# A change to a kernel

A Trainium2 kernel in raw Bass. Each change is traced through the code before it is run; then its result is given, and at the end why.

## The inputs

From the reference program:

~~~python
kernel_name = 'mk_decoder_preln_d1_seqx_r4_2eb16f'
~~~

The reference program's inputs, by name, type and shape:

~~~text
x: float32 [4, 512, 1024]
ctx_1024: float32 [4, 64, 256]
mask_SxS2_ff0: float32 [512, 64]
L0_attn_Wq: float32 [1024, 1024]
L0_attn_bq: float32 [1024]
L0_attn_Wk: float32 [512, 1024]
L0_attn_bk: float32 [512]
L0_attn_Wv: float32 [512, 1024]
L0_attn_bv: float32 [512]
L0_ffn_gate_q: int32 [3584, 1024]
L0_ffn_gate_absmax: float32 [57344]
L0_ffn_up_q: int32 [3584, 1024]
L0_ffn_up_absmax: float32 [57344]
L0_ffn_down_q: int32 [1024, 3584]
L0_ffn_down_absmax: float32 [57344]
~~~

## The kernel

This version passes the check below. Parts that the changes do not touch are left out, as marked.

~~~python
import math
import numpy as np
import concourse.bass as bass
from concourse import mybir
from collections import namedtuple
from contextlib import ExitStack
FP32 = mybir.dt.float32
FP16 = mybir.dt.float16
BF16 = mybir.dt.bfloat16
INT32 = mybir.dt.int32
ALU = mybir.AluOpType
ACT = mybir.ActivationFunctionType
AX_X = mybir.AxisListType.X
B, T, C = 4, 512, 1024
H, KV, D = 32, 16, 32
TC, KVX = 64, 8
M = 3584
P = 128
CT = C // P
QT = T // P
RT = B * QT
UNITS = KV // 4
PAIRS = 4
# ... lines 24 to 28 left out
W_SCALE = 256.0
# ... lines 30 to 32 left out
SELF_SCALE = 1.0 / math.sqrt(H)
# ... lines 34 to 47 left out
class Memory:
    def __init__(self, nc, ctx):
# ... lines 50 to 79 left out
        self.px_last = values.rearrange("p b n -> p (b n)")[:, 0:2 * HALF].rearrange("p (b n) -> p b n", b=2)
# ... lines 81 to 85 left out
        self.ident_b = sb("ident_b", [P, P], BF16)
        self.mask_qk = sb("mask_qk", [P, P], BF16)
# ... lines 88 to 99 left out
        self.p32 = sb("p32", [P, 3, HALF], FP32)
# ... lines 101 to 104 left out
        self.ps = ctx.enter_context(nc.psum_tensor("ps", [P, 8, HALF], FP32))
        self.bank = [self.ps[:, i, :] for i in range(8)]
        units = [self.x_unit[:, n, :, :, :].rearrange("p q a r -> p (q a r)") for n in range(2)]
        self.last_row = [self.x_row[:, 0, :]] + units + [self.x_row[:, 1, :]]
        self.feed_homes(arena)
    def feed_homes(self, arena):
# ... lines 111 to 136 left out
        self.line_first, self.line = held + [p_l[1][:, 0:HALF]], held + [self.p32[:, 2, :]]
        self.quarter_first = pieces(p_h[0], HALF) + pieces(p_h[1], HALF)
        self.quarter = pieces(xT[:, block:2 * block].bitcast(FP32), HALF)
        self.w_sum_first, self.w_sum = pieces(p_l[0], HALF), [self.p32[:, n, :] for n in range(2)]
# ... lines 141 to 151 left out
class Feed:
# ... lines 153 to 158 left out
    SET = 4
# ... lines 160 to 167 left out
    SUM_SLOT = {M2: 0, M1: 1, M6: 0, M5: 1, M7: 0}
    DIRECT = {M4: 1, M3: 2}
    PRODUCTS = (M2, M1, M3, M6, M4, M5, M7)
    POS = {m: n for n, m in enumerate(PRODUCTS)}
    DRAWN = (2, 3, 0, 1, 4, 5, 6, 7)
    PS_LINE = 6
    def __init__(self, nc, ctx, t, dram):
        def sb(name, shape, dt):
            return ctx.enter_context(nc.sbuf_tensor(name, shape, dt))
        def sem(name):
            return ctx.enter_context(nc.semaphore(name))
        self.nc, self.t, self.dram = nc, t, dram
# ... lines 180 to 185 stand in the diff
        self.pair_root = sem("pair_root")
        self.pair_xn = sem("pair_xn")
        self.pair_turned = sem("pair_turned")
        self.x_copied = sem("fx_copied")
        self.x_summed = sem("fx_summed")
        self.x_high = sem("fx_high")
        self.x_low = sem("fx_low")
        self.codes_loaded = [sem(f"codes_loaded{i}") for i in range(2)]
        self.scales_loaded = [sem(f"scales_loaded{i}") for i in range(2)]
        self.lined = sem("lined")
        self.lut = sem("lut")
        self.scaled = sem("scaled")
# ... lines 198 to 203 left out
    def row(self, j, which):
        if j < self.SET:
            return (self.t.row_a, self.t.row_b)[which]
        return self.t.last_row[j % 4] if which else self.t.xn[:, j % 2, :]
    def held(self, j, n):
        return self.t.copies[:, n, :]
    def x_sum(self, j, n):
        return self.t.sums[j // self.SET][n]
    def x_part(self, j, m, half):
        if j < self.SET:
            return self.t.fx0[m][:, half, :, P * j:P * j + P]
        return self.t.fx1[:, j - self.SET, m, half, :, :]
    def x_of(self, nb, m, half, c):
        return self.t.fx1[:, :, m, half, c, :] if nb else self.t.fx0[m][:, half, c, :]
    def turned_banks(self, j):
        return (2, 3) if j < 6 else (4, 5)
    def load_pair(self, sp, j):
        if j % self.SET:
            at = j - 1 if j < self.SET else j - 2
            if at >= 0 and (j < self.SET or at >= self.SET):
                sp.wait_ge(self.pair_turned, 4 * at + 4)
# ... lines 225 to 236 stand in the diff
            dve.wait_ge(self.pair_stat, base + 2)
            self.nc.vector.bn_aggr(self.mean_var[:, j % 2, which, :], self.stats[:, which, :, :])\
                .then_inc(self.pair_stat, 1)
# ... lines 240 to 258 stand in the diff
            if j > 0:
                pe.wait_ge(self.x_summed, 5 * j)
        else:
            pe.wait_ge(self.x_summed, 5 * j + 1)
            pe.wait_ge(self.x_copied, 2 * j + 2)
        for dst, (which, half) in zip(self.turned_banks(j), (((0, 0), (1, 1)), ((1, 0), (0, 1)))[phase]):
            for c in range(self.KT):
                at = P * (self.KT * half + c)
                mm = self.nc.tensor.transpose(self.t.bank[dst][:, P * c:P * c + P], self.row(j, which)[:, at:at + P],
                                              self.t.ident[:, :])
            mm.then_inc(self.pair_turned, 1)
    def copy_turned(self, act, j, n):
        act.wait_ge(self.pair_turned, 4 * j + n + 1)
        if j >= 1:
            act.wait_ge(self.x_summed, 5 * j)
            act.wait_ge(self.x_low, 7 * (j - 1) + n + 1)
        self.nc.scalar.activation(self.held(j, n), self.t.bank[self.turned_banks(j)[n]], ACT.Copy)\
            .then_inc(self.x_copied, 1)
    def sum_turned(self, dve, j, n):
        first, second = [self.t.bank[at] for at in self.turned_banks(j)]
# ... lines 279 to 282 left out
        if j % self.SET:
            dve.wait_ge(self.x_low, 7 * (j - 1) + n + 3)
        self.nc.vector.tensor_tensor(self.x_sum(j, n), src, self.held(j, held), op).then_inc(self.x_summed, 1)
# ... lines 286 to 288 left out
    def x_cut_high(self, act, j, n):
        if n < 2:
            act.wait_ge(self.x_copied, 2 * j + n + 1)
        else:
            act.wait_ge(self.x_summed, 5 * j + n - 1)
        self.nc.scalar.activation(self.x_part(j, self.X_ORDER[n], 0), self.x_source(j, n), ACT.Copy)\
            .then_inc(self.x_high, 1)
    def x_cut_low(self, pool, j, n):
        m = self.X_ORDER[n]
        pool.wait_ge(self.x_high, 7 * j + n + 1)
# ... lines 299 to 328 left out
    def maximum(self, side):
        return self.t.bank[self.PS_LINE + side]
# ... lines 331 to 333 left out
    def load_codes(self, sp, t):
        chunk, kind, half = self.tile_at(t)
        cols = slice(HALF * half, HALF * half + HALF)
        if t == 0:
            sp.wait_ge(self.x_low, 7 * (self.SET - 1) + 4)
# ... lines 339 to 342 left out
    def load_scales(self, sp, t):
        chunk, kind, half = self.tile_at(t)
        cols = slice(HALF * half, HALF * half + HALF)
        if t == 0:
            sp.wait_ge(self.x_low, 7 * self.SET)
# ... lines 348 to 353 left out
    def draw(self, act, t, part):
        if part == 0:
            act.wait_ge(self.codes_loaded[t % 2], 16 * (t // 2 + 1))
        for m in self.DRAWN[4 * part:4 * part + 4]:
# ... lines 358 to 362 left out
            if n == 0:
                op = self.nc.scalar.activation(out, self.t.codes[:, t % 2, :], ACT.Relu, scale=slope,
                                               bias=(self.t.above, self.t.below)[side])
            else:
                op = self.nc.scalar.activation(out, self.t.codes[:, t % 2, :], ACT.Copy, scale=slope, bias=intercept)
# ... lines 368 to 376 left out
    def subtract(self, dve, t):
# ... lines 378 to 385 left out
        elif d is not None and 1 <= d < early:
            dve.wait_ge(self.d_low, d)
        elif d is not None and d >= early + 4:
# ... lines 389 to 391 left out
    def scale(self, pool, t):
        pool.wait_ge(self.scales_loaded[t % 2], 32 * (t // 2 + 1))
        pool.wait_ge(self.lut, self.LUT * (t + 1))
        self.nc.gpsimd.tensor_tensor(self.quarter(t), self.quarter(t), self.t.scales[:, t % 2, :], ALU.mult)\
# ... lines 396 to 423 left out
def attention(nc, ctx, block, t, feed, dram):
# ... lines 425 to 436 left out
    var_eps, rstd = roots[:, 0, :], roots[:, 1, :]
# ... lines 438 to 443 left out
    p32 = t.p32
# ... lines 445 to 461 left out
    last_row = t.last_row
    bank = t.bank
    S_BANK, PROJ_BANK, T_BANK, O_BANK, XO_BANK = 0, 2, 4, 6, 7
    MAX_COL = 264
    S_OF, T_OF = (0, 0, 1, 0, 1), (0, 1, 0, 1, 1)
# ... lines 467 to 494 left out
    ln_low = sem("ln_low")
# ... lines 496 to 522 left out
    x_turned = sem("x_turned")
    x_high = sem("x_high")
    x_low = sem("x_low")
    x_done = sem("x_done")
    x_recip = sem("x_recip")
    x_read = sem("x_read")
    x_added = sem("x_added")
    last_cleared = sem("last_cleared")
    NP = UNITS * PAIRS
    NS = B * NP
    NU = B * UNITS
    NX = QT * 4
# ... lines 535 to 540 stand in the diff
    TO = NS + 4
    LATE_X = NX * (B - 1)
    def wide_p(f):
        n = (f - CHUNKS * WIDE) % RING
        return p32[:, (CHUNKS * WIDE + n) % 3, :] if n < 3 else t.p_wide[n - 3]
    def kind_in(s):
        return s - FROM if 0 <= s - FROM < NP * B else None
    def kind_out(s, k):
        return kind_in(s - 1) if k == 0 else None
    def v_cut_in(s):
        for u in ((s + 2) // 4, (s + 3) // 4):
            if 0 <= u < NU and s == PAIRS * u - 2:
# ... lines 553 to 559 left out
    def turn_in(s):
        if s == TO - 1:
            return "cross", B - 1, 0
        b, i = divmod(s, NP)
# ... lines 564 to 576 left out
    def turn_bank(s):
        return T_BANK + 1 if s == TO - 1 else PROJ_BANK + 1 - s % 2
    LN_ORDER = [("first", 0, i) for i in range(QT)]
    LN_ORDER += [turn_in(s) for s in range(TO) if turn_in(s)]
    LATE_ROWS = [(("cross", B - 1, 1), (-1, 0, 1)), (("cross", B - 1, 2), (2, 3, 4)), (("cross", B - 1, 3), (4, 5, 6))]
    LN_ORDER += [at for at, turns in LATE_ROWS]
    LATE_SLOTS = {("cross", B - 1, i): i % 2 for i in range(QT)}
    LN_AT = {at: n for n, at in enumerate(LN_ORDER)}
    RAW_ORDER = [at for at in LN_ORDER if at[0] == "first" and at[1] > 0]
# ... lines 586 to 590 left out
    LS_BANK, LT_BANK, LO_BANK, LN_BANK = 0, 5, 4, 1
# ... lines 592 to 604 left out
    def last_loaded(rt):
        if rt in (0, QT - 1):
            return x1_loaded[rt // 2], 16 * (2 * B - 1)
        return x_loaded[rt - 1], 16 * (QT * NU // 2 + 1)
# ... lines 609 to 629 left out
    def _(sp):
        def load_row(what, b, i):
            slot = xn_slot(what, b, i)
            users = [n for n in range(LN_AT[what, b, i]) if xn_slot(*LN_ORDER[n]) == slot]
            sp.wait_ge(ln_turned, 2 * users[-1] + 2)
            sp.dma_start(xn[:, slot, :], dram["x"][b, P * i:P * i + P, :]).then_inc(row_loaded[1], 16)
        def store_turned(what, b, i):
            sp.wait_ge(ln_low, 2 * LN_AT[what, b, i] + 2)
            sp.dma_start(dram["xT"][b % 2, i, :, :], x1T[:, :, :, :].rearrange("p a c n -> p (a c n)"))\
                .then_inc(turned_stored, 16)
        def load_turned(b, i):
# ... lines 641 to 643 left out
            else:
                sp.wait_ge(proj_done, NP * b)
# ... lines 646 to 656 left out
        def store_x1(u):
            sp.wait_ge(o_added, PAIRS * (u + 1))
            for q, dst in enumerate(unit_cols(dram["x1"], u)):
                sp.dma_start(dst, x_unit[:, u % 2, q, :, :]).then_inc(x1_stored[u % 2], 16)
# ... lines 661 to 668 left out
        def store_x2(c, rt):
            sp.wait_ge(x_added, NX * c + 4 * (rt + 1))
# ... lines 671 to 686 left out
        def stack_rows(u, kind):
# ... lines 688 to 690 left out
            for r in range(3):
                half = (0, 0, 1)[r] if kind == 0 else (0, 1, 0)[r]
                if kind == 0:
                    dst = t.k_rows[D * r:D * r + D, u % 2, :, :]
                else:
                    dst = t.q_rows[D * r:D * r + D, u % 2, :, :] \
                        .rearrange("d (j two) t -> d j two t", two=2)[:, :, kind - 1, :]
                src = dram["nat"][u % 2, kind, :, T * half:T * half + T].rearrange("(j d) t -> d j t", d=D)
                sp.dma_start(dst, src).then_inc(rows_stacked[kind], 16)
# ... lines 700 to 714 left out
        def lay_keys(c):
            sp.wait_ge(ctx_low, 2 * c + 1)
            if c >= 1:
                sp.wait_ge(x_scored, NX * c)
            for r in range(4):
                rows, cols = slice(D * r, D * r + D), slice(TC * r, TC * r + TC)
                for n, dst in enumerate((t.kx_h, t.kx_l)):
                    sp.dma_start(dst[rows, :, cols], k_cut[rows, n, :, :]).then_inc(kx_laid, 16)
        def lay_values(c):
            sp.wait_ge(ctx_low, 2 * c + 2)
            if c >= 1:
                sp.wait_ge(x_done, NX * c)
            for j in range(2):
                rows, cols = slice(TC * j, TC * j + TC), slice((D + 1) * j, (D + 1) * j + D)
                for n, dst in enumerate((t.vx_h, t.vx_l)):
                    sp.dma_start(dst[rows, :, cols], v_cut[rows, n, :, :]).then_inc(vx_laid, 16)
        def step(s):
            b, i = divmod(s, NP)
# ... lines 733 to 744 left out
            if x >= 0 and x % 4 == 0:
                store_x2(x // NX, x % NX // 4)
            if s % 2 == 0 and 0 <= s < NS:
# ... lines 748 to 775 left out
            if j is not None:
                if j == 0:
                    sp.wait_ge(proj_done, NP * B)
# ... lines 779 to 782 left out
        for i in range(QT):
            dst = xn[:, i, :] if i < 2 else x_row[:, i - 2, :]
            sp.dma_start(dst, dram["x"][0, P * i:P * i + P, :]).then_inc((row_loaded, late_loaded)[i // 2][i % 2], 16)
# ... lines 786 to 802 left out
        for s in range(0, TO):
            step(s)
            if s == NS + 1:
# ... lines 806 to 808 left out
                for rt in range(QT - 1):
                    sp.dma_start(last_row[rt], dram["x1"][B - 1, P * rt:P * rt + P, :])\
                        .then_inc(last_loaded(rt)[0], 16)
# ... lines 812 to 816 left out
        sp.dma_start(last_row[QT - 1], dram["x1"][B - 1, P * (QT - 1):P * QT, :])\
            .then_inc(last_loaded(QT - 1)[0], 16)
# ... lines 819 to 823 left out
        def store_last(rt):
            sp.wait_ge(x_added, LATE_X + 4 * (rt + 1))
            sp.dma_start(dram["x2"][B - 1, P * rt:P * rt + P, :], last_row[rt]).then_inc(feed.last_stored[rt], 16)
# ... lines 827 to 837 left out
        sp.wait_ge(ln_turned, 2 * len(LN_ORDER))
# ... lines 839 to 846 left out
    def _(pool):
        def ln_root(at):
            pool.wait_ge(ln_stat, 4 * at + 4)
            nc.gpsimd.tensor_tensor(rstd[:, at % 4:at % 4 + 1], var_eps[:, at % 4:at % 4 + 1], t.minus_half[:, :],
                                    ALU.pow).then_inc(ln_rstd, 1)
        def low_part(f):
            n, k = f // CHUNKS, f % CHUNKS
            pool.wait_ge(p_high, f + 1)
            nc.gpsimd.tensor_tensor(p_l[:, n % 2, k, :], p32[:, f % 3, :], p_h[:, n % 2, k, :],
# ... lines 856 to 868 left out
        def add_cross(x, row):
            n = x % NX
            pool.wait_ge(x_read, x + 1)
            cols = row[:, 8 * D * (n % 4):8 * D * (n % 4 + 1)]
            nc.gpsimd.tensor_tensor(cols, ox32[:, x % 2, :, :].rearrange("p a d -> p (a d)"), cols, ALU.add)\
                .then_inc(x_added, 1)
        def step(s):
            x = cross_in(s)
            for f in (5 * s - 4, 5 * s - 3):
                if 0 <= f < CHUNKS * WIDE:
                    low_part(f)
                if f == 5 * s - 4 and 2 <= s <= NS + 1:
# ... lines 881 to 894 left out
            if y is not None:
                add_cross(y, x_row[:, x1_slot(y % NX // 4), :])
# ... lines 897 to 902 left out
        def first_weights(n):
            if n in (3, 5, 7, 9):
                if n == 3:
                    pool.wait_ge(o_done, NS)
                feed.scale(pool, (n - 3) // 2)
# ... lines 908 to 919 left out
        nc.gpsimd.affine_select(out=t.ident[:, :], in_=t.ident[:, :], compare_op=ALU.not_equal, fill=1.0, base=0,
# ... lines 921 to 924 left out
        cleared = [t.ident_b, t.mask_qk, t.mask_kq, t.v32, t.kx_h, t.kx_l, t.vx_h, t.vx_l]
# ... lines 926 to 928 left out
        nc.gpsimd.affine_select(out=t.ident_b[:, :], in_=t.ident_b[:, :], compare_op=ALU.not_equal, fill=1.0,
                                base=0, pattern=[[-1, P]], channel_multiplier=1).then_inc(selected, 1)
        nc.gpsimd.affine_select(out=t.mask_qk[:, :], in_=t.mask_qk[:, :], compare_op=ALU.is_ge, fill=NEG, base=0,
                                pattern=[[-1, P]], channel_multiplier=1).then_inc(selected, 1)
        nc.gpsimd.affine_select(out=t.mask_kq[:, :], in_=t.mask_kq[:, :], compare_op=ALU.is_ge, fill=NEG, base=0,
# ... lines 934 to 946 left out
        ln_root(LN_AT["cross", B - 1, 1])
        pool.wait_ge(v_out, NU)
        pool.wait_ge(o_done, NS)
        nc.gpsimd.memset(t.vx_last, 0.0).then_inc(last_cleared, 1)
        for j in range(2):
            pool.wait_ge(last_cleared, 1 + j)
            nc.gpsimd.memset(t.vx_last[TC * j:TC * j + TC, :, (D + 1) * j + D:(D + 1) * j + D + 1], 1.0)\
                .then_inc(last_cleared, 1)
        pool.wait_ge(last_cleared, 3)
        for n in range(NX + 3):
            x = LATE_X + n
            if n < NX:
# ... lines 959 to 968 stand in the diff
                feed.root(pool, 4 + n // 13)
            first_weights(n)
            for low in {12: (0, 1), 13: (2, 3), 14: (4,), 15: (5, 6)}.get(n, ()):
                feed.x_cut_low(pool, 4, low)
    @block.tensor
    def _(pe):
        turned_in = {PROJ_BANK: 0, PROJ_BANK + 1: 0, LN_BANK: 0, T_BANK + 1: 0}
        pairs_turned = [0]
        def pair_turn(j, phase):
            if phase == 0:
                for n in range(2):
                    pe.wait_ge(ln_low, turned_in[PROJ_BANK + n])
                    pe.wait_ge(*kind_read(NP * B - 1 - n))
                pairs_turned[0] = j + 1
            feed.turn(pe, j, phase)
        def ln_turn(at, half, dst, free=()):
            what = LN_ORDER[at]
            pe.wait_ge(ln_xn, at + 1)
            if turned_in[dst]:
                pe.wait_ge(ln_low, turned_in[dst])
            if dst in (PROJ_BANK, PROJ_BANK + 1) and pairs_turned[0]:
                pe.wait_ge(feed.x_summed, 5 * pairs_turned[0])
            for ready in free:
                pe.wait_ge(*ready)
            for c in range(4):
                mm = nc.tensor.transpose(bank[dst][:, P * c:P * c + P],
# ... lines 995 to 997 left out
            turned_in[dst] = 2 * at + half + 1
        def kind_read(q):
            u, kind = q // 4, q % 4
            return (v_out, u + 1) if kind == 3 else (proj_out, 3 * u + kind + 1)
        def project(q, piece):
            u, kind = q // 4, q % 4
            b, g = u // UNITS, u % UNITS
            dst = bank[PROJ_BANK + q % 2]
            cols = slice(HALF * g + P * kind, HALF * g + P * kind + P)
            if piece == 0:
                pe.wait_ge(ln_low, turned_in[PROJ_BANK + q % 2])
                if q == 0:
                    pe.wait_ge(ln_low, 2 * QT)
                elif q % NP == 0:
                    for i in range(2):
                        pe.wait_ge(turned_loaded[i], 16 * b)
                if q >= 2:
                    pe.wait_ge(*kind_read(q - 2))
            if q % NP == 0 and b > 0:
# ... lines 1017 to 1020 left out
                for c in range(CT // 2 * (piece % 2), CT // 2 * (piece % 2 + 1)):
                    for m, (w, half) in enumerate(((t.w_h, 0), (t.w_h, 1), (t.w_l, 0))):
                        mm = nc.tensor.matmul(dst[:, rows], w[:, c, cols], xT[:, first:first + 2, half, c, :],
                                              start=(c == 0 and m == 0), stop=(c == CT - 1 and m == 2))
            elif kind < 3:
                for c in (2 * piece, 2 * piece + 1):
                    if b == 0 and kind == 0:
                        pe.wait_ge(w_low, 4 * g + piece + 1)
                    for m, (w, half) in enumerate(((t.w_h, 0), (t.w_h, 1), (t.w_l, 0))):
                        mm = nc.tensor.matmul(dst[:, :], w[:, c, cols], xT[:, :, half, c, :],
                                              start=(c == 0 and m == 0), stop=(c == CT - 1 and m == 2))
            else:
                rows = slice(P * piece, P * piece + P)
                for c in range(CT):
                    for m, (w, half) in enumerate(((t.w_h, 0), (t.w_h, 1), (t.w_l, 0))):
                        mm = nc.tensor.matmul(dst[:, rows], xT[:, piece, half, c, :], w[:, c, cols],
                                              start=(c == 0 and m == 0), stop=(c == CT - 1 and m == 2))
                if q % NP == NP - 1 and piece < 3:
# ... lines 1039 to 1041 left out
        def score(n, k):
# ... lines 1043 to 1054 left out
            dst = bank[S_BANK + S_OF[k]]
            for col, hh, qt, keys in score_parts(k):
                nc.tensor.matmul(dst[:, col:col + keys], t.q_rows[0:96, u % 2, 2 * j + hh, P * qt:P * qt + P],
                                 t.k_rows[0:96, u % 2, j, 0:keys], start=True, stop=False)
                mm = nc.tensor.matmul(dst[:, col + P * qt:col + P * qt + P], t.ident_b[:, :], t.mask_qk[:, :],
                                      start=False, stop=True)
            mm.then_inc(scored, 1)
        def turn_max(m):
# ... lines 1063 to 1067 left out
            nc.tensor.transpose(bank[O_BANK][0:PAIRS * QT, MAX_COL:MAX_COL + P],
                                row_max[:, 2 * half:2 * half + 2, :, :].rearrange("p j a q -> p (j a q)"),
                                t.ident[:, :]).then_inc(max_turned, 1)
        def t_score(n, k):
# ... lines 1072 to 1081 left out
            dst = bank[T_BANK + T_OF[k]]
            for col, hh, kt in t_parts(k):
                nc.tensor.matmul(dst[:, col:col + T - P * kt], t.k_rows[0:97, u % 2, j, P * kt:P * kt + P],
                                 t.q_rows[0:97, u % 2, 2 * j + hh, P * kt:T], start=True, stop=False)
                mm = nc.tensor.matmul(dst[:, col:col + P], t.ident_b[:, :], t.mask_kq[:, :],
                                      start=False, stop=True)
            mm.then_inc(t_scored, 1)
        def weigh_wide(n):
# ... lines 1090 to 1093 left out
            pe.wait_ge(max_out, min(n // 2 + (n % 2), NS // 2 - 1) + 1)
            pe.wait_ge(o_read, n)
            for qt in range(QT):
                for hh in range(2):
                    col = (D + 1) * (2 * qt + hh)
                    for kt in range(qt + 1):
                        k, at = t_place(hh, kt, qt)
                        mm = nc.tensor.matmul(bank[O_BANK][:, col:col + D + 1], wide_p(CHUNKS * n + k)[:, at:at + P],
                                              t.v32[:, u % 2, kt, j, :], start=(kt == 0), stop=(kt == qt))
            mm.then_inc(o_done, 1)
        def weigh(n):
# ... lines 1105 to 1108 left out
            pe.wait_ge(max_out, min(n // 2 + (n % 2), NS // 2 - 1) + 1)
            if n >= 1:
                pe.wait_ge(o_read, n)
            for qt in range(QT):
                for hh in range(2):
                    col = (D + 1) * (2 * qt + hh)
                    for kt in range(qt + 1):
# ... lines 1116 to 1119 left out
                        out = bank[O_BANK]
# ... lines 1121 to 1127 left out
        def x_score(x, dst, turned):
            n = x % NX
            if n == 0:
                pe.wait_ge(kx_laid, 16 * 8 * (x // NX + 1))
            for part in range(2):
                g = 2 * (n % 4) + part
                for i, (half, k) in enumerate(((0, t.kx_h), (1, t.kx_h), (0, t.kx_l))):
                    mm = nc.tensor.matmul(bank[dst][:, 256 * part:256 * part + 256],
                                          turned[:, half, g, :], k[:, g, :], start=(i == 0), stop=(i == 2))
            mm.then_inc(x_scored, 1)
        def x_turn(x, dst, e):
            pe.wait_ge(x_exp, x + 1)
            for i in range(4):
                mm = nc.tensor.transpose(bank[dst][:, P * i:P * i + P], e[:, P * i:P * i + P], t.ident[:, :])
            mm.then_inc(x_turned, 1)
        def x_weigh(x, dst, high, low):
            n = x % NX
            pe.wait_ge(x_low, x + 1)
            if n == 0:
                pe.wait_ge(vx_laid, 16 * 4 * (x // NX + 1))
            W = 2 * (D + 1)
            for i in range(4):
                g = 2 * (n % 4) + i // 2
                for m, (p, v) in enumerate(((high, t.vx_h), (high, t.vx_l), (low, t.vx_h))):
                    mm = nc.tensor.matmul(bank[dst][:, W * i:W * i + W], p[:, P * i:P * i + P],
                                          v[:, g, :], start=(m == 0), stop=(m == 2))
            mm.then_inc(x_done, 1)
        def last_weigh(x):
            n = x % NX
            pe.wait_ge(x_high, x + 1)
            if n == 0:
                pe.wait_ge(vx_laid, 16 * (4 * (B - 1) + 2))
                pe.wait_ge(last_cleared, 3)
            W = 2 * (D + 1)
            for i in range(4):
                g = 2 * (n % 4) + i // 2
                mm = nc.tensor.matmul(bank[LO_BANK][:, W * i:W * i + W], t.px_last[:, x % 2, P * i:P * i + P],
                                      t.vx_last[:, g, :], start=True, stop=True)
            mm.then_inc(x_done, 1)
        def step(s):
            x, y = cross_in(s), crossed(s - 1 - X_LAG, s)
            if s == -2:
# ... lines 1170 to 1175 stand in the diff
                if 0 <= f < CHUNKS * NS:
                    t_score(f // CHUNKS, f % CHUNKS)
                if k == 0 and x is not None:
                    if x % 4 == 0:
                        pe.wait_ge(ln_low, 2 * LN_AT["cross", x // NX, x % NX // 4] + 2)
                    if s + 1 < NS:
                        pe.wait_ge(maxed, CHUNKS * (s + 2))
                    else:
                        pe.wait_ge(x_masked, x)
                    x_score(x, S_BANK + XS_OF, x2T)
                if k == 1:
                    if s % 2 == 0 and 0 <= s < NS:
                        turn_max(s // 2)
                    if y is not None:
                        pe.wait_ge(t_exp, min(CHUNKS * (s - 1) + 3, CHUNKS * NS))
                        if y >= 1:
                            pe.wait_ge(x_low, y)
                        x_turn(y, T_BANK + XT_OF, s32[:, y % 2, :])
                if turn_in(s) and k in (1, 3):
                    at = LN_AT[turn_in(s)]
                    free = (t_exp, CHUNKS * NS) if s == TO - 1 else kind_read(min(s - 1 - FROM, NP * B - 1 - (s + 1) % 2))
                    ln_turn(at, k // 2, turn_bank(s), (free,))
                if pair_in(s) is not None and k in (1, 3):
                    pair_turn(pair_in(s), k // 2)
                if k == 3 and y is not None:
                    if y >= 1:
                        pe.wait_ge(x_read, y)
                    x_weigh(y, XO_BANK, px_h, px_l)
                if k == 4 and 1 <= s <= NS:
# ... lines 1205 to 1214 stand in the diff
                    if n % 4 == 0:
                        pe.wait_ge(ln_low, 2 * LN_AT["cross", B - 1, rt] + 2)
                    if n == 0:
                        pe.wait_ge(maxed, CHUNKS * NS)
# ... lines 1219 to 1234 stand in the diff
                    feed.turn(pe, 4 + n // 15, (n + 1) % 2 if n >= 15 else n - 11)
        pe.wait_ge(selected, 1)
        for i in range(4):
            for half in range(2):
                ln_turn(i, half, PROJ_BANK + half)
        for s in range(FROM, TO):
            if s == -2:
                pe.wait_ge(selected, 9)
            step(s)
        last_cross()
    @block.scalar
    def _(act):
        def cut_w(n):
            act.wait_ge(w_loaded[n % 4], 16 * (n // 4 + 1))
            g, c = n // 4, 2 * (n % 4)
            nc.scalar.activation(t.w_h[:, c:c + 2, HALF * g:HALF * g + HALF], w_raw[n % 4], ACT.Copy,
                                 scale=W_SCALE).then_inc(w_high, 1)
        def ln_high_part(at, half, src, dst):
            act.wait_ge(ln_turned, 2 * at + half + 1)
            nc.scalar.activation(dst[:, 0, 4 * half:4 * half + 4, :],
                                 bank[src][:, :].rearrange("p (c n) -> p c n", n=P), ACT.Copy)\
                .then_inc(ln_high, 1)
        def row_high(i):
            for half in range(2):
                ln_high_part(i, half, PROJ_BANK + half, xT[:, i, :, :, :])
        def turn_high(s, half):
# ... lines 1261 to 1265 left out
            elif half == 0 and what == "cross" and b == B - 1:
                act.wait_ge(proj_done, NP * B)
            elif half == 0 and what == "cross" and NX * b + 4 * i > 0:
                act.wait_ge(x_scored, NX * b + 4 * i)
            ln_high_part(LN_AT[what, b, i], half, turn_bank(s), turned_into(what, b, i))
        def proj_part(q):
# ... lines 1272 to 1280 left out
            nc.scalar.activation(proj32[:, q % 2, :], bank[PROJ_BANK + q % 2][:, :], ACT.Identity,
                                 bias=t.bias_qk[:, u % UNITS, kind:kind + 1], scale=1.0 / W_SCALE)\
# ... lines 1283 to 1297 left out
        def max_rows(m):
# ... lines 1299 to 1302 left out
            nc.scalar.activation(neg_max[:, half, :], bank[O_BANK][0:PAIRS * QT, MAX_COL:MAX_COL + P],
                                 ACT.Copy, scale=-1.0).then_inc(max_out, 1)
        def exps(f):
# ... lines 1306 to 1309 left out
            elif n in (3, 3 + CHUNKS):
                act.wait_ge(o_done, WIDE)
            elif n >= RING:
                act.wait_ge(o_done, WIDE + (n - RING) // CHUNKS + 1)
            nc.scalar.activation(p32[:, f % 3, :] if n < 0 else wide_p(f), bank[T_BANK + T_OF[f % CHUNKS]][:, :], ACT.Exp,
                                 scale=SELF_SCALE).then_inc(t_exp, 1)
        def high_part(f):
# ... lines 1317 to 1320 left out
            nc.scalar.activation(p_h[:, n % 2, k, :], p32[:, f % 3, :], ACT.Copy).then_inc(p_high, 1)
# ... lines 1322 to 1324 left out
        def x_high_part(x, src, high):
            act.wait_ge(x_turned, x + 1)
            nc.scalar.activation(high, bank[src][:, :], ACT.Copy).then_inc(x_high, 1)
        def step(s):
            x, y = cross_in(s), crossed(s - 1 - X_LAG, s)
            late = None
            for k in range(CHUNKS):
                f = 5 * s + k - 3
                if 0 <= f < CHUNKS * NS:
                    exps(f)
                if k == 1 and s % 2 == 0 and 0 <= s < NS:
# ... lines 1336 to 1356 left out
                if k == 1 and y is not None:
                    if y >= 1:
                        act.wait_ge(x_done, y)
                    x_high_part(y, T_BANK + XT_OF, px_h)
                j = pair_in(s)
                if j is not None and k == 2:
                    if j == 0:
                        act.wait_ge(turned_stored, 16 * len(RAW_ORDER))
                        act.wait_ge(proj_done, NP * B)
# ... lines 1366 to 1373 left out
        def first_weights(n):
            if 0 <= n < 8:
                if n == 0:
                    act.wait_ge(feed.pair_turned, 16)
                    act.wait_ge(o_done, NS)
                    act.wait_ge(o_read, NS)
                    act.wait_ge(x_read, LATE_X)
                feed.draw(act, n // 2, n % 2)
            for m in {6: (M2,), 7: (M4,), 8: (M1, M3), 9: (M6,), 10: (M5,), 11: (M7,)}.get(n, ()):
                if n == 6:
                    act.wait_ge(t_scored, CHUNKS * NS)
# ... lines 1385 to 1390 left out
            cut_w(n)
        act.wait_ge(small_loaded, 48)
        for s in range(FROM, TO):
            if s == -2:
                act.wait_ge(selected, 9)
            step(s)
            if s < 0:
                for n in range(2):
                    cut_w(4 + 2 * (s - FROM) + n)
        act.wait_ge(x_done, LATE_X - 1)
        x_high_part(LATE_X - 1, T_BANK + XT_OF, px_h)
        for n in range(5, 7):
# ... lines 1403 to 1418 stand in the diff
            if n == 12:
                act.wait_ge(x_done, LATE_X)
                act.wait_ge(o_added, NS)
                act.wait_ge(kx_laid, 16 * 8 * B)
            for high in {12: (0, 1, 2), 13: (3, 4), 14: (5, 6)}.get(n, ()):
                feed.x_cut_high(act, 4, high)
            first_weights(n)
    @block.vector
    def _(dve):
        def cut_w(n):
            g, c = n // 4, 2 * (n % 4)
            cols = (slice(None), slice(c, c + 2), slice(HALF * g, HALF * g + HALF))
            dve.wait_ge(w_high, n + 1)
            nc.vector.scalar_tensor_tensor(t.w_l[cols], w_raw[n % 4], W_SCALE, t.w_h[cols],
                                           ALU.mult, ALU.subtract).then_inc(w_low, 1)
        def cut_context(c, part):
            if part == 0:
# ... lines 1436 to 1438 left out
                nc.vector.tensor_scalar(k_raw[:, :, :], k_raw[:, :, :], CROSS_SCALE, None, ALU.mult)\
# ... lines 1440 to 1453 left out
        def ln_stats(at, row):
            s = at % 4
            for half in range(2):
                nc.vector.bn_stats(stats[:, at % 2, half, :], row[:, HALF * half:HALF * half + HALF])\
# ... lines 1458 to 1463 left out
        def ln_normal(at, row):
            s = at % 4
            slot = xn_slot(*LN_ORDER[at])
            dve.wait_ge(ln_rstd, at + 1)
            users = [n for n in range(at) if xn_slot(*LN_ORDER[n]) == slot]
            if users:
                dve.wait_ge(ln_turned, 2 * users[-1] + 2)
            nc.vector.tensor_scalar(xn[:, slot, :], row, mean_var[:, s, 0:1], rstd[:, s:s + 1],
                                    ALU.subtract, ALU.mult).then_inc(ln_xn, 1)
        def ln_low_part(at, half, src, dst):
            dve.wait_ge(ln_high, 2 * at + half + 1)
            cols = slice(4 * half, 4 * half + 4)
            nc.vector.tensor_tensor(dst[:, 1, cols, :], bank[src][:, :].rearrange("p (c n) -> p c n", n=P),
                                    dst[:, 0, cols, :], ALU.subtract).then_inc(ln_low, 1)
        def row_low(i):
            for half in range(2):
                ln_low_part(i, half, PROJ_BANK + half, xT[:, i, :, :, :])
        def turn_row(at):
            what, b, i = at
            if what == "cross" and b == B - 1:
                return last_row[i]
            return x_row[:, x1_slot(i), :] if what == "cross" else xn[:, xn_slot(*at), :]
        def turn_stats(at):
# ... lines 1487 to 1489 left out
            elif b == B - 1:
                dve.wait_ge(*last_loaded(i))
# ... lines 1492 to 1499 left out
        def v_biased(u):
# ... lines 1501 to 1503 left out
            bias = t.bias_v[:, P * g:P * g + P].unsqueeze(1).broadcast_to([P, QT, P])
            nc.vector.scalar_tensor_tensor(proj32[:, 1, :].rearrange("p (q n) -> p q n", n=P),
                                           bank[PROJ_BANK + 1][:, :].rearrange("p (q n) -> p q n", n=P),
                                           1.0 / W_SCALE, bias, ALU.mult, ALU.add).then_inc(v_out, 1)
# ... lines 1508 to 1515 left out
        def maximum(n, k):
            dve.wait_ge(scored, CHUNKS * n + k + 1)
            nc.vector.reduce_max(block_max[:, n % PAIRS, k, :],
                                 bank[S_BANK + S_OF[k]][:, :].rearrange("p (a n) -> p a n", n=P), AX_X)\
# ... lines 1520 to 1532 left out
        def pair_out(n):
            dve.wait_ge(o_done, n + 1)
            out = bank[O_BANK][:, 0:(D + 1) * 2 * QT].rearrange("p (s d) -> p s d", d=D + 1)
# ... lines 1536 to 1539 left out
            nc.vector.tensor_tensor(o32[:, n % 2, :, :, :].rearrange("p q a d -> p (q a) d"), out[:, :, 0:D],
                                    r_sum[:, n % 2, :].unsqueeze(2).broadcast_to([P, 2 * QT, D]), ALU.mult)\
                .then_inc(o_read, 1)
        def x_soft(x, src, s):
            s = s.rearrange("p (a t) -> p a t", t=TC)
            dve.wait_ge(x_scored, x + 1)
            nc.vector.tensor_tensor(s, bank[src][:, :].rearrange("p (a t) -> p a t", t=TC),
                                    t.mask[:, x % NX // 4, :].unsqueeze(1).broadcast_to([P, 8, TC]), ALU.add)\
# ... lines 1548 to 1550 left out
        def x_low_part(x, src, high, low):
            dve.wait_ge(x_high, x + 1)
            nc.vector.tensor_tensor(low, bank[src][:, :], high, ALU.subtract).then_inc(x_low, 1)
        def x_out(x, src):
            dve.wait_ge(x_done, x + 1)
            out = bank[src][:, 0:(D + 1) * 8].rearrange("p (s d) -> p s d", d=D + 1)
            nc.vector.reciprocal(rx_sum[:, x % 2, :], out[:, :, D]).then_inc(x_recip, 1)
            dve.wait_ge(x_recip, x + 1)
            if x >= 2:
                dve.wait_ge(x_added, x - 1)
            nc.vector.tensor_tensor(ox32[:, x % 2, :, :], out[:, :, 0:D],
                                    rx_sum[:, x % 2, :].unsqueeze(2).broadcast_to([P, 8, D]), ALU.mult)\
                .then_inc(x_read, 1)
        def step(s):
            b, i = divmod(s, NP)
            x, y = cross_in(s), crossed(s - 1 - X_LAG, s)
            late = None
            for k in range(CHUNKS):
                if 0 <= s + 2 < NS:
                    maximum(s + 2, k)
                if k == 0:
                    if 2 <= s <= NS + 1:
# ... lines 1573 to 1597 left out
                if j is not None and k == 4:
                    feed.normal(dve, j)
# ... lines 1600 to 1607 left out
            if y is not None:
                x_out(y, XO_BANK)
            if s % 2 == 1 and 0 <= s + 1 < NS:
# ... lines 1611 to 1640 left out
                    cut_w(4 + 2 * (s - FROM) + n)
            if s == -1:
                dve.wait_ge(selected, 9)
        for n in range(-2, NX + 4):
            x = LATE_X + n
            if n == -2:
                x_low_part(LATE_X - 1, T_BANK + XT_OF, px_h, px_l)
            for at, half in late_halves(n - 1):
                ln_low_part(LN_AT[at], half, LN_BANK, xT[:, at[2], :, :, :])
            if 0 <= n < NX:
                if n >= 3:
                    dve.wait_ge(x_turned, x - 2)
# ... lines 1653 to 1660 stand in the diff
            if n >= -1:
                for at in late_rows(0, n):
# ... lines 1663 to 1670 stand in the diff
                for at in range(1, 5):
                    feed.sum_turned(dve, 4 + n // 16, at)
            if 1 <= n <= 8:
                at = (n - 1) // 2
                if n == 2:
                    dve.wait_ge(o_done, NS)
                feed.greater(dve, at, range(4) if n % 2 else range(4, 6))
                if n % 2 == 0:
                    feed.subtract(dve, at)
    def banks_free(pe):
        pe.wait_ge(x_masked, NX * B)
        pe.wait_ge(x_high, NX * B)
        pe.wait_ge(x_read, NX * B)
        pe.wait_ge(ln_low, 2 * len(LN_ORDER))
    def arena_free(act):
        act.wait_ge(x_added, NX * B)
    def scores_done(engine):
        engine.wait_ge(x_scored, NX * B)
        engine.wait_ge(x_turned, NX * B)
    def scores_turned(pool):
        pool.wait_ge(x_turned, NX * B)
# ... lines 1692 to 1694 left out
def feed_forward(nc, ctx, block, t, feed, rest, dram):
# ... lines 1696 to 1728 left out
    ps, h_box, y = t.ps, t.h_box, t.y
# ... lines 1730 to 1824 left out
    def _(pool):
# ... lines 1826 to 1840 left out
        def half_step(k, nb):
# ... lines 1842 to 1849 left out
            feed.scale(pool, tiles[0])
# ... lines 1851 to 1864 left out
            feed.scale(pool, tiles[1])
# ... lines 1866 to 1876 left out
            else:
                for at in tiles[2:]:
                    feed.scale(pool, at)
# ... lines 1880 to 1896 left out
        for n, at in enumerate(LATE):
            feed.scale(pool, at)
# ... lines 1899 to 1902 left out
    def _(pe):
        def multiply(s, m):
# ... lines 1905 to 1912 left out
            if s == 0 and m == M3:
                pe.wait_ge(feed.x_summed, 30)
# ... lines 1915 to 1967 left out
    def _(act):
        def down_high(at):
# ... lines 1970 to 1974 left out
            elif chunk < 3:
                act.wait_ge(product, 7 * (NSET - 2))
            elif chunk < D_SLOTS:
# ... lines 1978 to 1983 left out
        def copy(s, n):
# ... lines 1985 to 1987 left out
            elif (s - 1) // 2 % 2:
# ... lines 1989 to 1992 left out
        def silu(s, c):
# ... lines 1994 to 2003 left out
            nc.scalar.activation(out, src, ACT.Silu, scale=1.0 / F_SCALE).then_inc(silu_done, 1)
# ... lines 2005 to 2045 left out
                for at in tiles[2:]:
                    feed.draw(act, at, 0)
                    feed.draw(act, at, 1)
                    down_high(at)
            if s >= 1 and k % 2 == 0:
                silu(s, C21)
                silu(s, C12)
        def copies(j):
            for n in range(2):
                feed.copy_turned(act, j, n)
        def highs(j, ns):
            for n in ns:
                feed.x_cut_high(act, j, n)
# ... lines 2059 to 2068 stand in the diff
        rest.scores_done(act)
        silu(0, C21)
        silu(0, C12)
        for k in range(NK):
            for nb in range(2):
                half_step(k, nb)
        for part in range(2):
            hidden_high(8 * GROUPS - 4 + part)
            feed.draw(act, LATE[0], part)
        for part in range(2):
            hidden_high(8 * GROUPS - 2 + part)
        for before, at in zip(LATE, LATE[1:]):
# ... lines 2081 to 2085 left out
    def _(dve):
# ... lines 2087 to 2090 left out
        def times_gate(s, c, src):
# ... lines 2092 to 2094 left out
            nc.vector.scalar_tensor_tensor(out, src, H_SCALE / F_SCALE, out, ALU.mult, ALU.mult).then_inc(h_done, 1)
# ... lines 2096 to 2152 left out
                        dve.wait_ge(product, 7 * s + POS[(M4, M5)[n]] + 1)
                        times_gate(s, c, ps_bank(s, 1 + n))
                    right_sum(s, n)
        def add_down(idx):
            r = idx % RT
            if idx < RT:
                dve.wait_ge(y_loaded[r], 16)
            dve.wait_ge(down_done, idx + 1)
            at = 2 * (idx % 3)
            nc.vector.scalar_tensor_tensor(y[r], ps[:, at:at + 2, :].rearrange("p a n -> p (a n)"),
                                           1.0 / (H_SCALE * F_SCALE), y[r], ALU.mult, ALU.add).then_inc(y_added, 1)
        def sums(j):
# ... lines 2165 to 2174 stand in the diff
        sums(7)
        for n in range(2):
            right_sum(0, n)
        finish(0)
        for k in range(NK):
            for nb in range(2):
                half_step(k, nb)
        finish(NSET - 1)
        for idx in range(NI):
            for at in tiles_in(idx):
                look_up(at)
            add_down(idx)
# ... lines 2187 to 2189 left out
        feed = Feed(nc, ctx, t, dram)
# ... lines 2191 to 2238 left out
~~~

## The check

Each version is built for the chip and then run in the instruction-level simulator with its race detector on. The run must end, and the outputs must be finite and agree with the reference within bounds. A version can fail by a data race, a semaphore race, a deadlock, NaN or inf, wrong values, a read of memory that it has not written, or a refusal by the build. The simulator fills memory that was never written with NaN and refuses most reads of bytes that still belong to an earlier tile.

## Change 1, to the kernel above

~~~diff
--- before.py
+++ after.py
@@ -180,6 +180,7 @@
         self.stats = t.f_stats
         moments = t.f_moments
         self.mean_var, self.var_eps, self.rstd = moments[:, :, :, 0:2], moments[:, :, :, 2], moments[:, :, :, 3]
+        self.mean = moments[:, :, :, 0]
         self.pair_loaded = [sem(f"pair_loaded{i}") for i in range(2)]
         self.last_stored = [sem(f"last_stored{i}") for i in range(QT)]
         self.pair_stat = sem("pair_stat")
@@ -225,12 +226,16 @@
         for which in range(1 if j >= self.SET else 2):
             src = self.dram["x2"][2 * (j // 4) + which, P * (j % 4):P * (j % 4) + P, :]
             sp.dma_start(self.row(j, which), src).then_inc(self.pair_loaded[j % 2], 16)
+    def stats_before(self, j):
+        return 8 * j + max(0, j - self.SET)
+    def roots_before(self, j):
+        return j + max(0, j - self.SET)
     def stat(self, dve, j, last_ready=None):
         dve.wait_ge(self.pair_loaded[j % 2], 32 * (j // 2 + 1) if j < self.SET else 64 + 16 * ((j - self.SET) // 2 + 1))
         for which in range(2):
             if which and last_ready:
                 dve.wait_ge(*last_ready)
-            row, base = self.row(j, which), 8 * j + 4 * which
+            row, base = self.row(j, which), self.stats_before(j) + 4 * which
             for half in range(2):
                 self.nc.vector.bn_stats(self.stats[:, which, half, :], row[:, HALF * half:HALF * half + HALF])\
                     .then_inc(self.pair_stat, 1)
@@ -240,19 +245,31 @@
             dve.wait_ge(self.pair_stat, base + 3)
             self.nc.vector.tensor_scalar(self.var_eps[:, j % 2, which:which + 1], self.mean_var[:, j % 2, which, 1:2],
                                          EPS, None, ALU.add).then_inc(self.pair_stat, 1)
+        if j >= self.SET:
+            mean = self.mean[:, j % 2, :]
+            self.nc.vector.tensor_scalar(mean, mean, -1.0, None, ALU.mult).then_inc(self.pair_stat, 1)
     def root(self, pool, j):
-        pool.wait_ge(self.pair_stat, 8 * j + 8)
+        pool.wait_ge(self.pair_stat, self.stats_before(j + 1))
         self.nc.gpsimd.tensor_tensor(self.rstd[:, j % 2, :], self.var_eps[:, j % 2, :],
                                      self.t.minus_half[:, :].broadcast_to([P, 2]), ALU.pow).then_inc(self.pair_root, 1)
+        if j >= self.SET:
+            pool.wait_ge(self.pair_root, self.roots_before(j) + 1)
+            mean = self.mean[:, j % 2, :]
+            self.nc.gpsimd.tensor_tensor(mean, mean, self.rstd[:, j % 2, :], ALU.mult).then_inc(self.pair_root, 1)
     def normal(self, dve, j):
         dve.wait_ge(self.pair_root, j + 1)
-        if j >= self.SET:
-            dve.wait_ge(self.last_stored[j % 4], 16)
         for which in range(2):
             row = self.row(j, which)
             self.nc.vector.tensor_scalar(row, row, self.mean_var[:, j % 2, which, 0:1],
                                          self.rstd[:, j % 2, which:which + 1], ALU.subtract, ALU.mult)\
                 .then_inc(self.pair_xn, 1)
+    def last_normal(self, act, j):
+        act.wait_ge(self.pair_root, self.roots_before(j + 1))
+        act.wait_ge(self.last_stored[j % 4], 16)
+        for which in range(2):
+            row = self.row(j, which)
+            self.nc.scalar.activation(row, row, ACT.Identity, scale=self.rstd[:, j % 2, which:which + 1],
+                                      bias=self.mean[:, j % 2, which:which + 1]).then_inc(self.pair_xn, 1)
     def turn(self, pe, j, phase):
         pe.wait_ge(self.pair_xn, 2 * j + 2)
         if phase == 0:
@@ -535,6 +552,7 @@
     NW = UNITS * CT // 2
     FROM = -6
     X_LAG = NP + 4
+    BUSY_FROM = NS - 6
     WIDE = NS - 2 * PAIRS
     RING = 3 + 2 * CHUNKS
     M1, M2, M3, M4, M5, M6, M7 = range(7)
@@ -959,10 +977,10 @@
                 shift(x, p32[:, x % 3, :])
             if n == 0:
                 add_cross(LATE_X - 1, x_row[:, 1, :])
-            if 2 <= n < NX + 2:
-                if (n - 2) % 4 == 0:
-                    pool.wait_ge(*last_loaded((n - 2) // 4))
-                add_cross(x - 2, last_row[(n - 2) // 4])
+            if 3 <= n < NX + 3:
+                if (n - 3) % 4 == 0:
+                    pool.wait_ge(*last_loaded((n - 3) // 4))
+                add_cross(x - 3, last_row[(n - 3) // 4])
             for at in late_rows(0, n):
                 ln_root(LN_AT[at])
             if n in (9, 13):
@@ -1170,6 +1188,8 @@
                 for piece in range(4):
                     project(kind_in(s), piece)
             for k in range(CHUNKS):
+                if s >= BUSY_FROM:
+                    stay_busy(XO_BANK)
                 if 0 <= s + 2 < NS:
                     score(s + 2, k)
                 f = 5 * s + k - 3
@@ -1205,10 +1225,13 @@
                     (weigh if s - 1 < WIDE else weigh_wide)(s - 1)
                 if kind_in(s) is not None and k < 4 and s != -2:
                     project(kind_in(s), k)
+        def stay_busy(dst):
+            for n in range(8):
+                nc.tensor.matmul(bank[dst][:, 392:512], t.ident_b[:, :], t.mask_qk[:, 0:120], start=True, stop=True)
         def last_cross():
             pe.wait_ge(x_low, LATE_X - 1)
             x_turn(LATE_X - 1, T_BANK + XT_OF, s32[:, (LATE_X - 1) % 2, :])
-            for n in range(NX + 2):
+            for n in range(NX + 3):
                 x = LATE_X + n
                 if n < NX:
                     rt = n // 4
@@ -1219,16 +1242,24 @@
                     else:
                         pe.wait_ge(x_masked, x)
                     x_score(x, LS_BANK, xT[:, rt, :, :, :])
+                    if n < 2:
+                        stay_busy(LT_BANK)
+                    elif n > 3:
+                        stay_busy(LO_BANK)
                 if n == 0:
                     pe.wait_ge(x_read, LATE_X - 1)
                     x_weigh(LATE_X - 1, XO_BANK, px_h, px_l)
-                if 1 <= n <= NX:
-                    if n >= 2:
-                        pe.wait_ge(x_high, x - 1)
-                    x_turn(x - 1, LT_BANK, p32[:, (x - 1) % 3, :])
-                if n >= 2:
-                    pe.wait_ge(x_read, x - 2)
-                    last_weigh(x - 2)
+                if 2 <= n < NX + 2:
+                    if n >= 3:
+                        pe.wait_ge(x_high, x - 2)
+                    x_turn(x - 2, LT_BANK, p32[:, (x - 2) % 3, :])
+                    if n > 3:
+                        stay_busy(LO_BANK)
+                if n >= 3:
+                    pe.wait_ge(x_read, x - 3)
+                    last_weigh(x - 3)
+                    if n < NX:
+                        stay_busy(LO_BANK)
                 for at, half in late_halves(n):
                     ln_turn(LN_AT[at], half, LN_BANK, ((x_masked, LATE_X), (maxed, CHUNKS * NS)))
                 if n in (11, 12, 15, 16):
@@ -1403,16 +1434,18 @@
             feed.x_cut_high(act, feed.SET - 1, n)
         for n in range(NX + 2):
             x = LATE_X + n
-            if 1 <= n <= NX:
-                if n == 1:
+            if 2 <= n < NX + 2:
+                if n == 2:
                     act.wait_ge(o_done, NS)
-                if n >= 3:
-                    act.wait_ge(x_done, x - 2)
-                x_high_part(x - 1, LT_BANK, t.px_last[:, (x - 1) % 2, :])
+                if n >= 4:
+                    act.wait_ge(x_done, x - 3)
+                x_high_part(x - 2, LT_BANK, t.px_last[:, (x - 2) % 2, :])
             if n < NX:
                 x_exps(x, p32[:, x % 3, :])
             for at, half in late_halves(n):
                 ln_high_part(LN_AT[at], half, LN_BANK, xT[:, at[2], :, :, :])
+            if n in (10, 14):
+                feed.last_normal(act, 4 + n // 14)
             if n in (11, 15):
                 for half in range(2):
                     feed.copy_turned(act, 4 + n // 15, half)
@@ -1653,8 +1686,8 @@
                 x_soft(x, LS_BANK, p32[:, x % 3, :])
             if n == 0:
                 x_out(LATE_X - 1, XO_BANK)
-            if 2 <= n < NX + 2:
-                x_out(x - 2, LO_BANK)
+            if 3 <= n < NX + 3:
+                x_out(x - 3, LO_BANK)
             if n >= 0:
                 for at in late_rows(1, n):
                     ln_normal(LN_AT[at], turn_row(at))
@@ -1663,8 +1696,6 @@
                     turn_stats(at)
             if n in (9, 13):
                 feed.stat(dve, 4 + n // 13, (x_added, LATE_X + 4 * (n // 13 + 1)))
-            if n in (10, 14):
-                feed.normal(dve, 4 + n // 14)
             if n in (11, 15):
                 feed.sum_turned(dve, 4 + n // 15, 0)
             if n in (12, 16):
@@ -2059,10 +2090,12 @@
         rest.arena_free(act)
         act.wait_ge(w_low, 7)
         highs(5, range(3))
+        feed.last_normal(act, 6)
         copy(0, 0)
         highs(5, range(3, 7))
         copy(0, 1)
         copies(6)
+        feed.last_normal(act, 7)
         highs(6, range(7))
         copies(7)
         highs(7, range(7))
@@ -2165,10 +2198,8 @@
             for n in range(5):
                 feed.sum_turned(dve, j, n)
         feed.stat(dve, 6, rest.row_done(2))
-        feed.normal(dve, 6)
         feed.stat(dve, 7, rest.row_done(3))
         sums(6)
-        feed.normal(dve, 7)
         differ(0)
         rest.scores_done(dve)
         left(0)
~~~

### Trace

1. Hunks in order.
- Feed init: `self.mean`, a view of column 0 of `moments`.
- `stat`: counts rebased by `stats_before`; negation of the mean for j >= 4, on `pair_stat`.
- `root`: second pool multiply, on `pair_root`. `normal` loses the `last_stored` wait. New ScalarE `last_normal` increments `pair_xn`.
- `BUSY_FROM = NS - 6`.
- Pool: `add_cross` lags by 3 rather than 2.
- PE `step`: `stay_busy(XO_BANK)`, bank 7, per k. New `stay_busy`: eight matmuls into columns 392:512.
- PE `last_cross`: loop of NX + 3; turn lags 2, weigh lags 3; `stay_busy` on LT (bank 5) and LO (bank 4).
- ScalarE late loop: high part lags 2; `last_normal` at n = 10, 14.
- VectorE late loop: `x_out` lags 3; `normal` removed.
- Feed-forward ScalarE and VectorE: `normal(6)`, `normal(7)` become `last_normal`.

2. Do the `pair_stat` counts agree? For j < 4 the base is 8j. `stats_before` of 4, 5, 6, 7, 8 gives 32, 41, 50, 59, 68, nine steps per late pair: two rows of four and one negation. The negation reads column 0 written by `bn_aggr`; the preceding `dve.wait_ge(self.pair_stat, base + 3)` with which = 1 covers both aggregates. The `var_eps` writes touch column 2 only. `root` waits for the total, so it sees the negated mean.

3. `pair_root`: `roots_before` of 4 to 8 is 4, 6, 8, 10, 12. `root(4)` raises it to 5 with the pow, waits `roots_before(j) + 1` = 5, then multiplies and raises to 6. `last_normal(4)` waits for 6. The result is row * rstd + (-mean * rstd), the same normalisation. Scale and bias are [P, 1] SBUF operands, which ScalarE takes as pointers; the gpsimd multiply has only SBUF operands.

4. Can two engines' increments of `pair_xn` mix? VectorE makes the first eight, ScalarE the rest. ScalarE reaches `last_normal(4)` after `act.wait_ge(feed.pair_turned, 16)` in its `first_weights(0)`, and pair_turned 16 needs `turn(3)`, which waits for pair_xn 8. Ordered.

5. Does `stat(6)` overwrite moments of slot 0 that ScalarE still reads for j = 4? VectorE has by then passed the `sum_turned` calls for pairs 4 and 5, which rest on copies, turns and pair_xn. Slot 1 for `stat(7)` is covered the same way by pair 5. The in-place write of `last_row` keeps `act.wait_ge(self.last_stored[j % 4], 16)`, moved into `last_normal`; the statistics reads precede through `pair_root`.

6. The late pipeline, NX = 16, LATE = L.
- n = 3: PE scores L+3, turns L+1 after x_high L+1, weighs L. ScalarE made L's high part at n = 2 from the turn PE made at n = 2.
- n = 9: VectorE softens L+9 after x_turned L+7, so slot (L+9)%3, last held by L+6, is free. Then `x_out(L+6)`. ScalarE writes px_last for L+7 after x_done L+6, so the weigh of L+5, its old slot user, is finished.
- n = 18: PE weighs L+15, VectorE reads it, pool adds it, within loops of 19, 22 and 19 trips. ScalarE's last high part is n = 17, x = L+15.
All sixteen items are handled on each engine.

7. Is there a cycle around the statistics? VectorE at n = 9 waits x_added L+4, which pool supplies at n = 6. Pool's `root(4)` at n = 9 waits for that stat, ScalarE at n = 10 waits for the root, PE's `turn(4)` at n = 11 waits for pair_xn 10. ScalarE copies at 11, VectorE sums at 11. For j = 5 the trips are 13, 14, 15. In feed-forward, ScalarE normalises 6 before `copies(6)` and 7 after it; VectorE runs both stats before `sums(6)`. The pool's root calls there are left out. No cycle in the printed lines.

8. `stay_busy` operands: ident_b [128,128] and mask_qk [128,120] in bf16, 120 fp32 columns in one bank, start and stop both set. `pe.wait_ge(selected, 9)` precedes s = -2, well before BUSY_FROM. Each start clears written bits of the whole bank, yet weigh groups there finish within one call, so no open sum is broken. Values in columns 0:264 stay.

9. What orders the bank? `stay_busy` contains no wait. On LT for n = 0, 1: the TO-1 turn into bank 5 is closed by the n = 0 wait `ln_low ... + 2`, and the first turn into LT is at n = 2. No reader is left in that bank from the printed lines.

10. On LO: `last_weigh(x - 3)` ends with `mm.then_inc(x_done, 1)`, and the next PE instructions are `stay_busy(LO_BANK)` when n < NX. At n = 3 that is eight writes to bank 4, columns 392:512. VectorE at n = 3 runs `x_out(L, LO_BANK)`, released by x_done L+1, reading columns 0:264 of bank 4 on all partitions, twice. Nothing orders the eight matmuls after x_read L+1; that wait stands only in front of the next `last_weigh`, at n = 4. The bytes are disjoint, but the bank and all four quadrants are shared.

11. Do disjoint columns excuse it? The Trainium skill's PSUM page says not: a TensorE write and a VectorE read in one bank and quadrant collide whatever the columns, raise an error and corrupt the reader; guarding must be by bank and quadrant. The passing code guards by bank too: `weigh` waits on `max_out`, though ScalarE reads columns 264:392 and weigh writes 0:264. At n = 4 the burst after `x_score` meets the same read, since x_masked x is raised before VectorE's `x_out(x - 4)`.

12. The first place is earlier. In `step(s)`, s >= NS - 6, `x_weigh(y, XO_BANK, ...)` at k = 3 raises x_done; at k = 4 `stay_busy(XO_BANK)` writes bank 7 while VectorE's `x_out(y, XO_BANK)` may read it. `pe.wait_ge(x_read, y)` covers only the previous y and comes before the weigh. Which s have a y is decided by `crossed`, left out; bank 4 needs none of that.

13. Weighing: counts, lags, in-place rows and moments close. The unguarded bursts into banks 7 and 4 beside VectorE reads are unordered on every schedule, first in `step`, then at n = 3. The forecast is a PSUM bank conflict reported as a data race. The remaining doubt is whether the detector judges by bank or by bytes; by bytes the columns are disjoint and the version would run through.

Verdict before the run: it fails with a data race (chance of passing: 36 in 100).

### Result

The version failed with a data race.

~~~text
PsumBankConflict: PSUM bank conflict (core 0): PE WRITE(ps) and the earlier DVE READ(ps) both use PSUM bank 7, partitions 0-31, and nothing orders them: the earlier instruction is DVE instruction #1006 and engine PE is only synchronized with DVE instructions through #1002.
Prior Instruction I-19475 : DVE TensorTensor wait:S[x_added]>=35 out=[dt.float32@arena_set+8192:[[14376, 128], [1, 256]]] in=[dt.float32@ps_set+3584:[[4096, 128], [33, 8], [1, 32]], dt.float32@rx_sum_set:[[16, 128], [1, 8], [0, 32]]] op=AluOpType.mult  update:S[x_read]++1
Current Instruction I-12711 :  PE Matmult out=[dt.float32@ps_set+3976:[[4096, 128], [1, 120]]] in=[dt.bfloat16@mask_qk_set:[[128, 128], [1, 120]], dt.bfloat16@ident_b_set:[[128, 128], [1, 128]]] start_tensor_calc=True stop_tensor_calc=True tile_size=(128, 128) tile_position=(0, 0) 
~~~

## Trying a fix

Steps 10 to 12 found it. The Matmult at `ps_set+3976`, 3584 + 392, is `stay_busy(XO_BANK)`; the TensorTensor reading `ps_set+3584` is the multiply of `x_out`. Its `x_added` >= 35 gives x = 36. Each burst belongs directly before a guarded write to the same bank, likewise in `last_cross`.

~~~diff
--- before.py
+++ after.py
@@ -1189,6 +1189,4 @@
                     project(kind_in(s), piece)
             for k in range(CHUNKS):
-                if s >= BUSY_FROM:
-                    stay_busy(XO_BANK)
                 if 0 <= s + 2 < NS:
                     score(s + 2, k)
@@ -1203,4 +1201,6 @@
                     else:
                         pe.wait_ge(x_masked, x)
+                    if s >= BUSY_FROM:
+                        stay_busy(S_BANK + XS_OF)
                     x_score(x, S_BANK + XS_OF, x2T)
                 if k == 1:
@@ -1211,4 +1211,6 @@
                         if y >= 1:
                             pe.wait_ge(x_low, y)
+                        if s >= BUSY_FROM:
+                            stay_busy(T_BANK + XT_OF)
                         x_turn(y, T_BANK + XT_OF, s32[:, y % 2, :])
                 if turn_in(s) and k in (1, 3):
@@ -1221,4 +1223,6 @@
                     if y >= 1:
                         pe.wait_ge(x_read, y)
+                    if s >= BUSY_FROM:
+                        stay_busy(XO_BANK)
                     x_weigh(y, XO_BANK, px_h, px_l)
                 if k == 4 and 1 <= s <= NS:
@@ -1242,9 +1246,9 @@
                     else:
                         pe.wait_ge(x_masked, x)
+                    if n > 3:
+                        stay_busy(LS_BANK)
                     x_score(x, LS_BANK, xT[:, rt, :, :, :])
                     if n < 2:
                         stay_busy(LT_BANK)
-                    elif n > 3:
-                        stay_busy(LO_BANK)
                 if n == 0:
                     pe.wait_ge(x_read, LATE_X - 1)
@@ -1253,12 +1257,12 @@
                     if n >= 3:
                         pe.wait_ge(x_high, x - 2)
+                    if n > 3:
+                        stay_busy(LT_BANK)
                     x_turn(x - 2, LT_BANK, p32[:, (x - 2) % 3, :])
-                    if n > 3:
-                        stay_busy(LO_BANK)
                 if n >= 3:
                     pe.wait_ge(x_read, x - 3)
-                    last_weigh(x - 3)
                     if n < NX:
                         stay_busy(LO_BANK)
+                    last_weigh(x - 3)
                 for at, half in late_halves(n):
                     ln_turn(LN_AT[at], half, LN_BANK, ((x_masked, LATE_X), (maxed, CHUNKS * NS)))
~~~

Every moved burst follows the waits that free its bank for the next write: `maxed` or `x_masked`, `x_low` with `t_exp` or `x_high`, and `x_read`. The next call overwrites the burst's columns or, in the weigh banks, leaves them unread. No wait or count is added, so no new cycle arises. The unprinted bank choices `XS_OF` and `XT_OF`, and a fault hidden in the late ScalarE normalisation, remain the risks; they weigh less than the repair. Chance of passing: 82 in 100.

The patched version passed the check.

The run confirms that the check finds no conflict with the bursts placed behind existing waits; no chip ran the patched version. The patch cures the fault and adds no wait. It gives up part of the filler: a step has at most three bursts where it had five, and in the moved places PE waits first and bursts afterwards. No run tested the `last_cross` hunks alone, so they are not proven singly. No other printed burst needs mending.

## Why change 1 failed

The rule that decides the case is that a TensorE write and a VectorE read are kept apart by bank and quadrant, not by bytes. It stands in the message and in the Trainium skill's PSUM page, which measured such pairs at disjoint columns: PSUM_COLLISION and wrong data in the reader. A run on a chip in which the two overlap in time would show that fault. Before the change, `x_weigh`, behind the `x_read` wait, made the printed attention code's TensorE writes to bank 7.

The trace in hindsight. Step 12 decided it: a bank 7 burst with no wait for `x_out`, though it names the wrong place as the first. Steps 10 and 11 supplied the mechanism and the bank rule. The result settles the doubt in step 13: the detector judges by bank, although the columns are disjoint.

Step 9 passes over two readers: `x_high_part` and `x_low_part` for `LATE_X - 1` read `T_BANK + XT_OF`, `XT_OF` is left out, and the n = 0 burst precedes the `x_low` wait inside `x_weigh`. Its conclusion still holds: at k = 1 `x_turn` waits for the exponentials only through chunk 2, while `t_score` has just put chunk 3 into bank 5 (`T_OF[3]` is 1), so in the passing kernel `XT_OF` cannot be 1. The patched version keeps that burst and passes.

Step 12 leaves s open because `crossed` is left out, but the message narrows it. A step weighs at most one item, the last step is 67, and `last_cross` takes over at item 47, so item 36 was weighed in step 57 at the latest. The bursts begin at s = 58, before the weigh of item 37 and its wait for `x_read` 37. The burst that collides first is therefore the one at k = 0 of step 58, beside the `x_out` of an item weighed in an earlier step. The burst at k = 4 is just as unguarded, but it is not the first place. The second fault, bank 4 at n = 3, was never reported by a run. The patched version still sends bursts to banks 4, 5 and 7, but those into 4 and 7 now stand behind the waits of the next write there.

To carry over. When filler matmuls are added to keep TensorE busy, find every VectorE and ScalarE read or write in the quadrants of the target bank that the burst writes, and see that a semaphore orders each before or after the burst; unused columns of a bank in use give no protection.
